# A change to a kernel

A Trainium2 kernel in raw Bass. Each change is traced through the code before it is run; then its result is given, and at the end why.

## The inputs

From the reference program:

~~~python
kernel_name = 'mk_cond_seq_d2_seqx_r4_7f09a1'
~~~

The reference program's inputs, by name, type and shape:

~~~text
x: float32 [4, 512, 256]
cond_2048: float32 [4, 512]
mask_BxS_ff1: float32 [4, 512]
L0_cond_pos: float32 [512, 1, 32]
L0_cond_rms_w: float32 [256]
L0_cond_w_cond: float32 [512, 512]
L0_cond_w_qkv: float32 [256, 768]
L0_cond_w_out: float32 [256, 256]
L1_cond_norm_w: float32 [256]
L1_cond_norm_b: float32 [256]
L1_cond_q_w: float32 [256, 256]
L1_cond_q_b: float32 [256]
L1_cond_k_w: float32 [256, 256]
L1_cond_k_b: float32 [256]
L1_cond_v_w: float32 [256, 256]
L1_cond_v_b: float32 [256]
L1_cond_emb_w: float32 [512, 512]
L1_cond_emb_b: float32 [512]
L1_cond_sb_norm_w: float32 [256]
L1_cond_sb_norm_b: float32 [256]
L1_cond_out_w: float32 [256, 256]
L1_cond_out_b: float32 [256]
~~~

## The kernel

This version passes the check below. Parts that the changes do not touch are left out, as marked.

~~~python
from contextlib import ExitStack
import concourse.bass as bass
from concourse import mybir
F32 = mybir.dt.float32
F16 = mybir.dt.float16
BF16 = mybir.dt.bfloat16
ALU = mybir.AluOpType
ACT = mybir.ActivationFunctionType
AX = mybir.AxisListType
P = 128
B, S, C, H = 4, 512, 256, 16
DH = C // H
HALF = DH // 2
TPB = S // P
NT = B * TPB
CT = C // P
COND = 2 * C
KC = COND // P
G = 4
NG = H // G
KT = TPB
W = DH + 1
W32 = 32
# ... lines 24 to 29 stand in the diff
NA, ND = 4, 3
SLOTS = 4
SHIFTS = 3
VALUES = 3
KEY_TILE = (("score", 1), ("score", 2), ("shift", 1), ("shift", 2), ("max", 1), ("pieces", None), ("output", None),
# ... lines 35 to 38 left out
LAST = B - 1
# ... lines 40 to 45 left out
def turn(kind, b):
    return ("turn", kind, b, 0), ("turn", kind, b, 1)
def qk(layer, b, *chunks):
    return tuple(("qk", layer, b, i) for i in chunks)
def v(layer, b):
    return ("v", layer, b, 0), ("v", layer, b, 1)
def y(layer, b):
    return ("y", layer, b, 0), ("y", layer, b, 1)
# ... lines 54 to 57 left out
def one(pair):
    return ((pair[0],), (pair[1],))
PIECES = {
    0: ((), qk(0, 3, 1), (), ()),
    1: (qk(0, 3, 2), (), qk(0, 3, 3), ()),
    2: ((("embed", 0),), (), (("embed", 1),), ()),
    3: ((("embed", 2),), (), (("embed", 3),), ()),
# ... lines 65 to 77 stand in the diff
PIECES[26] = (*one(turn("f1", 1)), (), ())
PIECES[27] = ((), (), y(1, 1)[:1], ())
PIECES[28] = ((), (), (), y(1, 1)[1:])
PIECES[30] = (*one(turn("f1", 2)), (), ())
# ... lines 82 to 89 stand in the diff
EARLY = (NG - 1) * G * DH
FIRST_BUSY = 14
LAST_BUSY = (10, 4)
PIECES = spread(PIECES)
OPENING = (
    some(("modulate",)) + (("busy", 6),) + some(*turn("p0", 0)) + (("busy", 6),) + some(*qk(0, 0, 0, 1, 2, 3))
    + some(*v(0, 0)[:1], *turn("p0", 1), *v(0, 0)[1:], *qk(0, 1, 0, 1, 2, 3), *v(0, 1), *turn("p0", 2)) + (("busy", 3),)
    + maxima(0, 0, 1, 0, 3) + some(*qk(0, 2, 0))
    + maxima(0, 0, 2) + maxima(0, 1, 1, 0) + some(*qk(0, 2, 1))
    + maxima(0, 1, 3, 2) + maxima(0, 2, 1) + some(*qk(0, 2, 2))
    + maxima(0, 2, 0, 3, 2) + some(*qk(0, 2, 3))
    + maxima(0, 3, 1, 0, 3) + some(*v(0, 2)[:1])
    + maxima(0, 3, 2) + maxima(1, 0, 1, 0) + some(*v(0, 2)[1:]) + (("maxima", 0),)
    + maxima(1, 0, 3, 2) + maxima(1, 1, 1) + some(*turn("p0", 3))
    + maxima(1, 1, 0, 3, 2) + some(*qk(0, 3, 0))
    + maxima(1, 2, 1, 0, 3, 2)
)
ROW_SCORES = {(0, 0): ((1, 3),), (0, 1): ((2, 0), (2, 1)), (0, 2): ((2, 2),), (0, 3): ((2, 3),)}
for _s in range(1, GROUPS - 2):
# ... lines 109 to 119 stand in the diff
        ("f0", 3), ("p1", 3), ("f1", 0), ("f1", 1), ("f1", 2), ("f1", 3)]
NORMAL = [u for u in USES if u[0] != "f0"]
def exists(group):
    return 0 <= group < GROUPS
def row_scores(s, k):
    return ROW_SCORES.get((s, k), ())
def key_tile(s, k):
    for op, h in KEY_TILE:
        if op in ("score", "shift"):
            yield op, s, k, h
        if op == "max":
            for n, j in row_scores(s, k):
                yield op, n, j, h
        if op == "pieces":
            if (s, k) in STATISTICS:
# ... lines 135 to 142 stand in the diff
            yield (op, s, k - 1) if k else (op, s - 1, KT - 1)
def order():
    yield from OPENING
    for s in range(GROUPS):
        for k in range(KT):
            yield from key_tile(s, k)
def places():
    a, d = {}, {}
    for entry in order():
# ... lines 152 to 156 left out
        if op in ("max", "output"):
            d[entry] = len(d)
        if op == "piece":
            ring = d if entry[1][0] in ("y", "modulate", "embed") or entry[1][:2] == ("turn", "f1") else a
            ring[entry[1]] = len(ring)
    return a, d
A, D = places()
# ... lines 164 to 167 left out
def maxed(s):
    return D["max", s, KT - 1, MAXED[-1]] + 1
def turned(use):
    return (D if use[0] == "f1" else A)[("turn",) + use + (CT - 1,)] + 1
def await_turned(engine, q, use):
    engine.wait_ge(q.d_made if use[0] == "f1" else q.a_made, turned(use))
def await_read(engine, q, use):
    kind, b = USES[use]
    layer = int(kind[1])
    if kind[0] == "p":
# ... lines 178 to 183 stand in the diff
    else:
        engine.wait_ge(q.shift_made, dve_shifts(n))
def dve_shifts(n):
    return n + 1 - len([i for i in POOL_SHIFTS if i <= n])
def pair(p):
    return range(2 * p, 2 * p + 2)
def columns(p):
    return slice(2 * p * P, (2 * p + 2) * P)
def last_normal(m):
    return m.XN[(len(NORMAL) - 1) % 2]
def sum_bank(m, t):
    return m.d_banks[t] if t < ND else m.ACC
def last_tokens(m):
    return m.xT[(len(USES) - 1) % 2]
# ... lines 198 to 201 left out
def build(nc, x, condT, mask, tables, vecs, w_cond, w_qkv, w_out, w_qkv1, v_b, emb_w, out_w, out_b, out):
# ... lines 203 to 206 left out
    with ExitStack() as ctx:
        def sb(name, shape, dt=F32):
            return ctx.enter_context(nc.sbuf_tensor(name, shape, dt))
        bank = [ctx.enter_context(nc.psum_tensor(f"bank{i}", [P, 512], F32))[:, :] for i in range(8)]
        m.a_banks, m.d_banks, m.ACC = bank[0:NA], bank[NA:NA + ND], bank[NA + ND]
        m.X = sb("X", [P, NT, C])
        m.O = [sb(f"O{i}", [P, TPB, C]) for i in range(2)]
        m.XN = [sb(f"XN{i}", [P, TPB, C]) for i in range(2)]
        m.xT = [sb(f"xT{i}", [P, CT, 512]) for i in range(2)]
# ... lines 216 to 221 stand in the diff
        m.kx0 = sb("kx0", [P, P], F16)
        m.idle = sb("idle", [P, 512], F16)
        m.shift = [sb(f"shift{i}", [P, 2, 512], F16) for i in range(SHIFTS)]
        m.row_max = [sb(f"row_max{i}", [P, 2, 2, KT]) for i in range(2)]
        m.neg_max = [sb(f"neg_max{i}", [P, 2, 2, 2, KT], F16) for i in range(2)]
        m.shift_rows = [sb(f"shift_rows{i}", [G * 2 * KT, P], F16) for i in range(2)]
        m.scaled = sb("scaled", [P, 2, 2, KT])
        m.masked = [sb(f"masked{i}", [P, 512], BF16) for i in range(ND)]
        m.inv_sum = sb("inv_sum", [P, KT, G, 1])
        m.mask_bias = sb("mask_bias", [P, B, 512])
        m.mask_row = sb("mask_row", [B, S])
        m.mask_part = [sb(f"mask_part{i}", [B, S], F16) for i in range(2)]
        m.wqkv = [sb(f"wqkv{i}", [P, CT, 3 * C]) for i in range(2)]
        m.wo = [sb(f"wo{i}", [P, CT, C]) for i in range(2)]
# ... lines 236 to 242 left out
        m.mod0_scale = sb("mod0_scale", [P, CT, B])
        m.mod0_shift = sb("mod0_shift", [P, CT, B])
        m.mod1 = sb("mod1", [P, 2, CT, B])
        m.last_mod = sb("last_mod", [P, 2, CT, 1])
# ... lines 247 to 251 left out
        m.moments = {kind: sb(f"moments_{kind}", [P, NT, 2]) for kind in ("p0", "p1", "f1")}
# ... lines 253 to 257 left out
        m.rstd = {kind: sb(f"rstd_{kind}", [P, NT]) for kind in ("p0", "p1", "f1")}
        m.tables = sb("tables", [P, 4, 512])
        m.cos, m.sin = [m.tables[:, i, :] for i in range(2)], [m.tables[:, 2 + i, :] for i in range(2)]
# ... lines 261 to 271 stand in the diff
        q.a_done = sem("a_done")
        q.d_made = sem("d_made")
# ... lines 274 to 279 stand in the diff
        q.pool_high = sem("pool_high")
        q.inv_made = sem("inv_made")
        q.xn_made = sem("xn_made")
        q.xn0_made = sem("xn0_made")
        q.part_pool = sem("part_pool")
        q.part_dve = sem("part_dve")
# ... lines 286 to 305 left out
        q.ident_made = sem("ident_made")
# ... lines 307 to 329 left out
        q.w1_in = sem("w1_in")
        q.emb_in = sem("emb_in")
        q.tables_in = sem("tables_in")
# ... lines 333 to 338 stand in the diff
        block = ctx.enter_context(nc.Block())
        @block.tensor
        def _(pe):
# ... lines 342 to 352 left out
        def _(sp):
            sync(sp, m, q)
def a_bank(m, place):
# ... lines 356 to 363 stand in the diff
def tensor(nc, pe, m, q):
    def a_free(place):
        if place >= NA:
            pe.wait_ge(q.a_done, place - NA + 1)
        return a_bank(m, place)
    def d_free(place):
        if place >= ND:
            pe.wait_ge(q.d_done, place - ND + 1)
        return d_bank(m, place)
    def score(s, k, h):
        slot, keys = s % SLOTS, slice(k * P, (k + 1) * P)
        i, rows = half(h)
        bank = a_free(A["score", s, k, h])
        nc.tensor.matmul(bank, m.k_s[slot][rows, i, keys], m.q_s[slot][rows, i, :], start=True, stop=False)
    def shift(s, k, h):
        layer, b = s // (B * NG), s // NG % B
# ... lines 380 to 386 left out
        nc.tensor.matmul(a_bank(m, A["score", s, k, h]), keys, m.shift[s % SHIFTS][rows, i, :],
                         start=False, stop=True).then_inc(q.a_made, 1)
    def row_score(n, k, h):
        slot, queries = n % SLOTS, slice(k * P, (k + 1) * P)
# ... lines 391 to 393 left out
        bank = d_free(D["max", n, k, h])
        nc.tensor.matmul(bank, m.q_s[slot][rows, i, queries], m.k_s[slot][rows, i, :],
                         start=True, stop=True).then_inc(q.d_made, 1)
    def values(s, k):
        pu, g = divmod(s, NG)
        if k == 0:
            if s:
                pe.wait_ge(q.acc_copied, s)
# ... lines 402 to 404 left out
            if g == 0 and pu < B:
                pe.wait_ge(q.a_done, A["v", 0, pu, 1] + 1)
            elif g == 0:
                pe.wait_ge(q.v_made, KT * (pu - B + 1))
        pe.wait_ge(q.a_done, scored(s, k))
        for h in range(G):
            last = nc.tensor.matmul(m.ACC[W32 * h:W32 * h + W, :], m.v_aug[pu % VALUES][:, k, G * g + h, :],
                                    m.probs[k][:, h, :], start=(k == 0), stop=(k == KT - 1),
                                    tile_position=(0, W32 * h), skip_group_check=True)
        last.then_inc(q.values_done, 1)
    def turn_shift(n):
        bank = a_free(A["shift", n]).bitcast(F16)
        await_shift(pe, q, n)
        nc.tensor.transpose(bank[0:G * 2 * KT, 0:P], m.neg_max[n % 2][:, :, :, :, :].rearrange("p a l i q -> p (a l i q)"),
                            m.ident16[:, :]).then_inc(q.a_made, 1)
    def turn_output(s):
        bank = d_free(D["output", s])
        pe.wait_ge(q.acc_copied, s + 1)
        for t in range(KT):
            last = nc.tensor.transpose(bank[:, t * P:(t + 1) * P], m.oT[:, t * P:(t + 1) * P], m.ident[:, :])
        last.then_inc(q.d_made, 1)
# ... lines 426 to 444 stand in the diff
    def queries_keys(piece):
        _, layer, b, i = piece
        use = USES.index((("p0", "p1")[layer], b))
        bank = a_free(A[piece])
        if i == 0:
            pe.wait_ge((q.w0_in, q.w1_in)[layer], 16)
            pe.wait_ge(q.a_done, turned(USES[use]))
        for k in range(CT):
            last = nc.tensor.matmul(bank, m.wqkv[layer][:, k, i * P:(i + 1) * P], m.xT[use % 2][:, k, :],
                                    start=(k == 0), stop=(k == CT - 1))
        last.then_inc(q.a_made, 1)
    def token_values(piece):
        _, layer, b, j = piece
        use = USES.index((("p0", "p1")[layer], b))
        bank = a_free(A[piece])
        for t in range(2):
            at = slice((2 * j + t) * P, (2 * j + t + 1) * P)
            for k in range(CT):
                last = nc.tensor.matmul(bank[:, t * C:(t + 1) * C], m.xT[use % 2][:, k, at],
                                        m.wqkv[layer][:, k, 2 * C:3 * C], start=(k == 0), stop=(k == CT - 1))
        last.then_inc(q.a_made, 1)
    def tokens_out(piece):
        _, layer, b, j = piece
        use = USES.index((("f0", "f1")[layer], b))
        bank = d_free(D[piece])
        if j == 0:
            pe.wait_ge(q.late_in, 64)
# ... lines 472 to 478 stand in the diff
                last = nc.tensor.matmul(bank[:, t * C:(t + 1) * C], m.xT[use % 2][:, k, at], m.wo[layer][:, k, :],
                                        start=(k == 0), stop=(k == CT - 1))
        last.then_inc(q.d_made, 1)
    def conditioning(piece, vector, chunks):
        bank = d_free(D[piece])
# ... lines 484 to 491 left out
    def last_batch():
        values(GROUPS - 1, KT - 1)
        pe.wait_ge(q.d_done, len(D))
        for p in range(PAIRS):
            pe.wait_ge(q.last_copied, p + 1)
            for t in pair(p):
                last = nc.tensor.transpose(m.d_banks[p][:, t % 2 * P:(t % 2 + 1) * P], m.oT[:, t * P:(t + 1) * P],
# ... lines 499 to 515 left out
    def last_products(p, k):
        pe.wait_ge(q.last_silu, CT * p + k + 1)
# ... lines 518 to 524 left out
    for op, *at in order():
# ... lines 526 to 539 left out
        if op == "piece":
            piece, = at
            if piece[0] == "turn":
                turn_tokens(piece)
            if piece[0] == "qk":
# ... lines 545 to 558 left out
def scalar(act, m, q):
    def made(place):
        act.wait_ge(q.a_made, place + 1)
        return a_bank(m, place)
    def exponential(s, k, h):
        bank = made(A["score", s, k, h])
        if s and h == SCORED[0]:
            act.wait_ge(q.values_done, KT * (s - 1) + k + 1)
        act.activation(m.probs[k][:, h, :], bank, ACT.Exp, scale=1.0 if s >= B * NG else float(DH) ** -0.5)\
# ... lines 568 to 575 stand in the diff
        if n >= 2:
            act.wait_ge(q.shift_in[(n - 2) % SHIFTS], 32 * ((n - 2) // SHIFTS + 1))
        act.activation(m.shift_rows[n % 2][:, :], bank[0:G * 2 * KT, 0:P], ACT.Copy).then_inc(q.a_done, 1)
    def tokens(piece):
        _, kind, b, h = piece
        use = USES.index((kind, b))
        if use >= 2 and kind != "f1":
            await_read(act, q, use - 2)
        to = m.xT[use % 2][:, h, :]
        if kind == "f1":
            act.wait_ge(q.d_done, D[piece] + 1)
            if b:
                act.wait_ge(q.silu_made, CT * (b - 1) + h + 1)
            act.activation(m.tanh[h], m.halved[h], ACT.Tanh).then_inc(q.tanh_made, 1)
            return
        bank = made(A[piece])
        if kind == "p0":
            act.wait_ge(q.d_done, D["modulate",] + 1)
# ... lines 594 to 601 stand in the diff
    def queries_keys(piece):
        _, layer, b, i = piece
        pu, side = B * layer + b, i // 2
        bank = made(A[piece])
        if pu == 2:
            act.wait_ge(q.rope_dve, 6 * (side + 1))
        if pu >= 3:
            act.wait_ge(q.part_pool, 4 * (pu - 3) + 2 * (side + 1))
        if layer:
            at = (K_B if side else Q_B) + i % 2
            act.activation(m.plain[pu % 2][side][:, i % 2, :], bank, ACT.Identity, bias=m.vecs[:, at:at + 1])\
                .then_inc(q.a_done, 1)
        else:
            act.activation(m.plain[pu % 2][side][:, i % 2, :], bank, ACT.Copy).then_inc(q.a_done, 1)
    def token_values(piece):
        _, layer, b, j = piece
        pu = B * layer + b
        bank = made(A[piece])
        if layer:
            if b and j == 0:
                act.wait_ge(q.v_made, KT * b)
            for t in range(2):
                at = MASK + TPB * b + 2 * j + t
                act.activation(m.v_tmp[:, 2 * j + t, :], bank[:, t * C:(t + 1) * C], ACT.Copy,
                               scale=m.vecs[:, at:at + 1]).then_inc((q.v_half, q.a_done)[t], 1)
        else:
            if pu >= VALUES:
                act.wait_ge(q.values_done, KT * NG * (pu - VALUES + 1))
            act.activation(m.v_aug[pu % VALUES][:, 2 * j:2 * j + 2, :, 0:DH].rearrange("p t h d -> p (t h) d"),
                           bank.rearrange("p (n d) -> p n d", d=DH), ACT.Copy).then_inc(q.a_done, 1)
    def last_batch():
        act.wait_ge(q.values_done, KT * GROUPS)
        act.wait_ge(q.d_made, D["output", GROUPS - 2] + 1)
        for p in range(PAIRS):
            act.activation(m.oT[:, columns(p)], m.ACC[:, columns(p)], ACT.Copy).then_inc(q.last_copied, 1)
# ... lines 637 to 639 left out
        await_read(act, q, len(USES) - 3)
# ... lines 641 to 651 left out
    for op, *at in order():
# ... lines 653 to 658 left out
        if op == "piece":
            piece, = at
            if piece == ("qk", 0, 0, 2):
                act.wait_ge(q.rstd0_made, 2)
                for t in range(TPB):
                    act.activation(m.XN[1][:, t, :], m.X[:, TPB + t, :], ACT.Copy,
                                   scale=m.rstd["p0"][:, TPB + t:TPB + t + 1]).then_inc(q.xn_made, 1)
# ... lines 666 to 671 left out
            if piece in HIGH_BEHIND:
                i = HIGH_BEHIND.index(piece)
                act.wait_ge(q.rope_dve, 3 * i + 3)
                act.activation(m.parts[:, 0, i, :], m.roped[0][i % 2][:, :], ACT.Copy).then_inc(q.high_made, 1)
    last_batch()
def normal_tile(engine, m, kind, src, to, t, at):
    if kind == "p0":
        return engine.tensor_scalar(to[:, t, :], src[:, t, :], m.rstd[kind][:, at:at + 1], None, ALU.mult)
    return engine.tensor_scalar(to[:, t, :], src[:, t, :], m.moments[kind][:, at, 0:1], m.rstd[kind][:, at:at + 1],
                                ALU.subtract, ALU.mult)
def vector(dve, m, q):
# ... lines 683 to 689 left out
    def maximum(n, k, h):
        bank = made(D["max", n, k, h])
        if k == 0 and n >= 2:
            await_shift(dve, q, n - 2)
        to = m.row_max[n % 2][:, h % 2, h // 2, k:k + 1]
        layer, b = n // (B * NG), n // NG % B
        if layer:
            if b == 0:
                dve.wait_ge(q.mask_step, 1)
            dve.tensor_tensor_reduce(m.masked[D["max", n, k, h] % ND][:, :], bank, m.mask_bias[:, b, :], 1.0, LOWEST, ALU.add, ALU.max, to)\
               .then_inc(q.d_done, 1)
        else:
            dve.tensor_reduce(to, bank, AX.X, ALU.max).then_inc(q.d_done, 1)
    def negate(n):
        dve.wait_ge(q.d_done, maxed(n))
        if n >= 2:
            dve.wait_ge(q.a_made, A["shift", n - 2] + 1)
        high, low = m.neg_max[n % 2][:, :, 0, :, :], m.neg_max[n % 2][:, :, 1, :, :]
        row_max = m.row_max[n % 2][:, :, :, :]
        dve.tensor_scalar(high, row_max, -1.0 / UNIT, None, ALU.mult).then_inc(q.shift_high, 1)
# ... lines 710 to 723 stand in the diff
        dve.tensor_tensor(m.O[pu % 2][:, :, g * G * DH:(g + 1) * G * DH].rearrange("p t (h d) -> p t h d", d=DH),
                          bank[:, :, :, 0:DH], m.inv_sum[:, :, :, :].broadcast_to([P, KT, G, DH]), ALU.mult)\
           .then_inc(q.d_done, 1)
    def statistics(kind, b, src, t0, tiles):
        for t in range(t0, t0 + tiles):
            stat(dve.bn_stats(m.stats[:, TPB * b + t, :], src(t)))
# ... lines 730 to 733 left out
    def residual(piece):
        _, layer, b, j = piece
        bank = made(D[piece])
        t = TPB * b + 2 * j
        to = m.X[:, t:t + 2, :]
        if layer:
            dve.wait_ge(q.bias_added, b + 1)
        else:
            dve.wait_ge(q.xn_made, TPB * max(b, 1))
        dve.tensor_tensor(to, bank.rearrange("p (t c) -> p t c", c=C), to, ALU.add).then_inc(q.d_done, 1)
    def take_statistics(kind, b, j):
        if kind == "p1":
            dve.wait_ge(q.d_done, D["y", 0, b, j] + 1)
            statistics(kind, b, lambda t: m.X[:, TPB * b + t, :], 2 * j, 2)
        else:
            dve.wait_ge(q.d_done, D["output", NG * (B + b) + NG - 1] + 1)
            statistics(kind, b, lambda t: m.O[b % 2][:, t, :], 0, TPB)
        if j != 0:
            aggregate(kind, b)
    def opening():
# ... lines 754 to 759 left out
        for t in range(TPB):
            normal_tile(dve, m, "p0", m.X[:, 0:TPB, :], m.XN[0], t, t).then_inc(q.xn0_made, 1)
# ... lines 762 to 775 left out
    def token_statistics(n, b0, b1):
# ... lines 777 to 786 left out
        dve.tensor_tensor(m.spread[:, t0:t1], mean, mean, ALU.mult).then_inc(q.p0_spread, 1)
# ... lines 788 to 790 left out
    def rope_begin(i):
        side, two = divmod(i, 2)
        x, z = m.roped[0][i % 2], m.roped[1][i % 2]
        dve.wait_ge(q.a_done, A["qk", 0, 0, 2 * side + 1] + 1)
        if i >= 2:
            dve.wait_ge(q.part_dve, i - 1)
        dve.tensor_tensor(x[:, :], m.plain[0][side][:, two, :], m.cos[two], ALU.mult).then_inc(q.rope_dve, 1)
        dve.tensor_tensor(z[:, :], m.plain[0][side][:, 1 - two, :], m.sin[two], ALU.mult).then_inc(q.rope_dve, 1)
        dve.wait_ge(q.rope_dve, 3 * i + 2)
        dve.tensor_tensor(x[:, :], x[:, :], z[:, :], ALU.add if two else ALU.subtract).then_inc(q.rope_dve, 1)
    def rope_end(i):
        dve.wait_ge(q.high_made, i + 1)
        dve.tensor_tensor(m.parts[:, 1, i, :], m.roped[0][i % 2][:, :], m.parts[:, 0, i, :], ALU.subtract)\
           .then_inc(q.part_dve, 1)
    def modulate():
        bank = made(D["modulate",])[:, 0:KC * B].rearrange("p (k b) -> p k b", b=B)
        dve.wait_ge(q.vecs_in, 16)
        for h in range(CT):
            dve.tensor_scalar(m.mod0_scale[:, h, :], bank[:, h, :], 1.0, m.vecs[:, RMS_W + h:RMS_W + h + 1],
                              ALU.add, ALU.mult).then_inc(q.mod_made, 1)
        dve.tensor_copy(m.mod0_shift[:, :, :], bank[:, CT:2 * CT, :]).then_inc(q.d_done, 1)
    def halve(piece):
        _, _, b, h = piece
        bank = made(D[piece])
        dve.wait_ge(q.mod1_step, 8)
        dve.wait_ge(q.part_pool, 4 * (B - 1))
        if b:
            dve.wait_ge(q.silu_made, CT * (b - 1) + h + 1)
        dve.tensor_scalar(m.halved[h], bank, m.mod1[:, 0, h, b:b + 1], m.mod1[:, 1, h, b:b + 1], ALU.mult, ALU.add)\
           .then_inc(q.d_done, 1)
    def embed(piece):
        c = piece[1]
        bank = made(D[piece])
        dve.tensor_scalar(m.e[:, c, :], bank[:, c * B:(c + 1) * B], 0.5, m.vecs[:, EMB_B + c:EMB_B + c + 1],
                          ALU.mult, ALU.add).then_inc(q.d_done, 1)
    def last_batch():
        O = m.O[LAST % 2]
# ... lines 828 to 833 left out
        def output_statistics(p):
# ... lines 835 to 837 left out
            dve.wait_ge(q.d_done, D["output", GROUPS - 2] + 1)
# ... lines 839 to 845 left out
        def moments(p):
# ... lines 847 to 850 left out
            at = slice(2 * p, 2 * p + 2)
# ... lines 852 to 854 left out
        def normal(p):
            dve.wait_ge(q.last_rstd, p + 1)
            for t in pair(p):
                dve.tensor_scalar(last_normal(m)[:, t, :], O[:, t, :], m.last_moments[:, t, 0:1],
                                  m.last_rstd[:, t:t + 1], ALU.subtract, ALU.mult).then_inc(q.last_normal, 1)
# ... lines 860 to 862 left out
        await_turned(dve, q, NORMAL[-3])
# ... lines 864 to 867 left out
        for t in range(TPB):
            to = m.X[:, TPB * LAST + t, :]
            dve.wait_ge(q.last_sum, t + 1)
            dve.tensor_tensor(to, sum_bank(m, t)[:, 0:C], to, ALU.add).then_inc(q.last_added, 1)
    opening()
    for op, *at in order():
        if op == "max":
            maximum(*at)
# ... lines 876 to 881 stand in the diff
                dve.wait_ge(q.d_done, D["output", GROUPS - 2] + 1)
                for t in range(TPB):
                    dve.bn_stats(m.last_stats[:, t, 0, :], m.O[LAST % 2][:, t, 0:EARLY]).then_inc(q.last_step, 1)
        if op == "statistics":
            take_statistics(*at)
        if op == "piece":
# ... lines 888 to 890 left out
            if piece[:2] == ("turn", "f1"):
# ... lines 892 to 895 left out
def silu_ready(engine, q, piece):
    _, _, b, h = piece
    use = USES.index(("f1", b))
    engine.wait_ge(q.tanh_made, CT * b + h + 1)
    await_read(engine, q, use - 2)
    return use % 2, h
def gpsimd(pool, m, q):
    def normal(kind, b):
        n = NORMAL.index((kind, b))
        if kind == "p0":
            pool.wait_ge(q.rstd0_made, b + 1)
        if n >= 2:
            await_turned(pool, q, NORMAL[n - 2])
        src = m.O[b % 2] if kind == "f1" else m.X[:, TPB * b:TPB * b + TPB, :]
        for t in range(TPB):
            normal_tile(pool, m, kind, src, m.XN[n % 2], t, TPB * b + t).then_inc(q.xn_made, 1)
    def rstd(kind, b):
        n = (0 if kind == "p1" else B) + b
        at = slice(TPB * b, TPB * b + TPB)
        order = [("p1", i) for i in range(B)] + [("f1", i) for i in range(B)]
        pool.wait_ge(q.moments_made, TPB * (moments_order.index((kind, b)) + 1))
        done = rstd_order.index((kind, b))
        if done:
            pool.wait_ge(q.rstd_step, 2 * done)
        pool.tensor_scalar(m.spread[:, at], m.moments[kind][:, at, 1], 1e-5, None, ALU.add).then_inc(q.rstd_step, 1)
# ... lines 921 to 936 stand in the diff
        x, z = m.roped[0][0], m.roped[1][0]
        pool.wait_ge(q.a_done, A["qk", 0, b, 2 * side + 1] + 1)
        pool.wait_ge(q.part_dve, 4)
        if n:
            pool.wait_ge(q.part_pool, n)
        pool.tensor_tensor(x[:, :], m.plain[b % 2][side][:, two, :], m.cos[two], ALU.mult).then_inc(q.rope_pool, 1)
        pool.tensor_tensor(z[:, :], m.plain[b % 2][side][:, 1 - two, :], m.sin[two], ALU.mult).then_inc(q.rope_pool, 1)
# ... lines 944 to 953 stand in the diff
        pool.wait_ge(q.v_half, 2 * b + j + 1)
        if j == 0:
            pool.wait_ge(q.values_done, KT * NG * (pu - VALUES + 1))
        for t in (2 * j, 2 * j + 1):
            at = MASK + TPB * b + t
            n = TPB * b + t
            if n:
                pool.wait_ge(q.v_made, n)
            pool.tensor_scalar(m.v_bias[:, :], m.vb_row[:, :], m.vecs[:, at:at + 1], None, ALU.mult)\
                .then_inc(q.bias_step, 1)
            pool.wait_ge(q.bias_step, n + 1)
# ... lines 965 to 970 stand in the diff
            moments_order.append(tuple(at[:2]))
    rstd_order = [u for u in NORMAL if u[0] != "p0"]
    pool.memset(m.minus_half[:, :], -0.5).then_inc(q.ident_made, 1)
    pool.memset(m.ident[:, :], 0.0).then_inc(q.ident_made, 1)
    pool.wait_ge(q.ident_made, 2)
    pool.affine_select(out=m.ident[:, :], in_=m.ident[:, :], compare_op=ALU.not_equal, fill=1.0, base=0,
                       pattern=[[-1, P]], channel_multiplier=1).then_inc(q.ident_made, 1)
    pool.wait_ge(q.ident_made, 3)
    pool.tensor_copy(m.ident16[:, :], m.ident[:, :]).then_inc(q.ident_made, 1)
    for t in m.shift:
        pool.memset(t[:, :, :], UNIT).then_inc(q.consts_made, 1)
    for t in m.v_aug:
        pool.memset(t[:, :, :, DH:W], 1.0).then_inc(q.ones_made, 1)
    for n in range(B):
        at = slice(TPB * n, TPB * n + TPB)
        if n == B - 1:
            pool.wait_ge(q.part_dve, 4)
# ... lines 988 to 995 left out
    pool.tensor_tensor(m.es[:, :, :], m.es[:, :, :], m.condT[:, :, :], ALU.mult).then_inc(q.es_step, 1)
    for b in range(1, B):
        for i in range(4):
# ... lines 999 to 1004 stand in the diff
            pool.tensor_scalar(m.mask_bias[:, :, :], m.mask_bias[:, :, :], -1.0, MASK_VALUE, ALU.add, ALU.mult)\
                .then_inc(q.mask_step, 1)
            pool.tensor_scalar(m.mask_row[:, :], m.mask_row[:, :], -1.0, MASK_VALUE / UNIT, ALU.add, ALU.mult)\
# ... lines 1008 to 1013 left out
    def modulation():
        pool.wait_ge(q.d_done, D["embed", KC - 1] + 1)
        for h in range(CT):
            for n, at in enumerate((SBN_W, SBN_B)):
                pool.tensor_scalar(m.mod1[:, n, h, :], m.e[:, h, :], 1.0, m.vecs[:, at + h:at + h + 1],
                                   ALU.add, ALU.mult).then_inc(q.mod1_step, 1)
        pool.wait_ge(q.mod1_step, 4)
        pool.tensor_tensor(m.mod1[:, 1, :, :], m.mod1[:, 1, :, :], m.e[:, CT:2 * CT, :], ALU.add)\
            .then_inc(q.mod1_step, 1)
        pool.wait_ge(q.mod1_step, 5)
        pool.tensor_copy(m.last_mod[:, :, :, :], m.mod1[:, :, :, LAST:B]).then_inc(q.mod1_step, 1)
        pool.wait_ge(q.mod1_step, 6)
        for n in range(2):
            pool.tensor_scalar(m.mod1[:, n, :, :], m.mod1[:, n, :, :], 0.5, None, ALU.mult).then_inc(q.mod1_step, 1)
# ... lines 1028 to 1033 stand in the diff
            .then_inc(q.bias_added, 1)
        if b:
            add_bias(b - 1, 1)
# ... lines 1037 to 1042 stand in the diff
        project(b)
    add_bias(LAST, 1)
    def negate(n):
        i = POOL_SHIFTS.index(n)
        pool.wait_ge(q.d_done, maxed(n))
        pool.wait_ge(q.a_made, A["shift", n - 2] + 1)
        if i:
            pool.wait_ge(q.pool_shift, i)
        high, low = m.neg_max[n % 2][:, :, 0, :, :], m.neg_max[n % 2][:, :, 1, :, :]
        pool.tensor_scalar(m.scaled[:, :, :, :], m.row_max[n % 2][:, :, :, :], -1.0 / UNIT, None, ALU.mult)\
            .then_inc(q.pool_high, 1)
        pool.wait_ge(q.pool_high, 2 * i + 1)
        pool.tensor_copy(high, m.scaled[:, :, :, :]).then_inc(q.pool_high, 1)
        pool.wait_ge(q.pool_high, 2 * i + 2)
        pool.tensor_tensor(low, m.scaled[:, :, :, :], high, ALU.subtract).then_inc(q.pool_shift, 1)
    for b in range(LAST):
        negate(NG * (B + b) + 6)
        rstd("f1", b)
        normal("f1", b)
        negate(NG * (B + b) + 7)
        for h in range(CT):
            i, h = silu_ready(pool, q, ("turn", "f1", b, h))
            pool.tensor_scalar(m.tanh[h], m.tanh[h], 1.0, None, ALU.add).then_inc(q.tanh_step, 1)
            pool.wait_ge(q.tanh_step, CT * b + h + 1)
            pool.tensor_tensor(m.xT[i][:, h, :], m.tanh[h], m.halved[h], ALU.mult).then_inc(q.silu_made, 1)
        for n in (NG * (B + b) + 8, NG * (B + b) + 9):
            if n in POOL_SHIFTS:
                negate(n)
    for p in range(PAIRS):
        at = slice(2 * p, 2 * p + 2)
# ... lines 1073 to 1094 stand in the diff
                sp.wait_ge(made, i + 1)
# ... lines 1096 to 1107 stand in the diff
    def load(n, to, parts_of):
        pu, g = divmod(n, NG)
        sp.dma_start(to[n % SLOTS][:, :, :], parts_of[pu, G * g:G * (g + 1)]
                     .rearrange("(i a) l u d t -> (a l u d) i t", a=2)).then_inc(q.operands_in[n % SLOTS], 16)
# ... lines 1112 to 1118 stand in the diff
        load_keys(n)
    def shift(n):
        sp.wait_ge(q.a_done, A["shift", n] + 1)
        if n >= SHIFTS:
            sp.wait_ge(q.a_done, scored(n - SHIFTS, KT - 1))
# ... lines 1124 to 1129 stand in the diff
        sp.dma_start(m.out[b, 2 * j * P:(2 * j + 2) * P, :].rearrange("(t p) c -> p t c", p=P), m.X[:, t:t + 2, :])\
            .then_inc(q.y_out, 16)
    sp.dma_start(m.condT[:, :, :], m.in_condT).then_inc(q.cond_in, 16)
    load_x(0)
    sp.dma_start(m.vecs[:, :], m.in_vecs).then_inc(q.vecs_in, 16)
    sp.wait_ge(q.x_in[0], 16)
    load_x(1)
    for i in range(4):
        sp.dma_start(m.tables[:, i, :], m.in_tables[i].unsqueeze(0).broadcast_to([H, HALF, S])).then_inc(q.tables_in, 16)
    for b in range(2, B):
        load_x(b)
    sp.dma_start(m.wo[0][:, :, :], m.in_wo).then_inc(q.late_in, 16)
    sp.dma_start(m.mask_bias[:, :, :], m.mask.rearrange("b t -> (b t)").partition_broadcast(P)).then_inc(q.mask_in, 16)
    sp.dma_start(m.mask_row[:, :], m.mask).then_inc(q.mask_in, 16)
    sp.dma_start(m.wqkv[1][:, :, :], m.in_wqkv1).then_inc(q.w1_in, 16)
    sp.dma_start(m.wo[1][:, :, :], m.in_wo1).then_inc(q.late_in, 16)
    sp.dma_start(m.vb_row[:, :], m.v_b.partition_broadcast(P)).then_inc(q.late_in, 16)
    sp.dma_start(m.ob_row[:, :], m.out_b.partition_broadcast(P)).then_inc(q.late_in, 16)
    sp.wait_ge(q.d_made, D["modulate",] + 1)
    sp.dma_start(m.wc[:, :, :], m.emb_w).then_inc(q.emb_in, 16)
    first_parts()
    for n in range(1, 3):
        operands(n)
# ... lines 1153 to 1164 stand in the diff
                for part in range(2):
                    row = ROWS * a + 2 + part
                    sp.dma_start(m.kx[row:row + 1, :, :], m.mask_part[part][:, :]).then_inc(q.mask_rows, 16)
        if s in OUT_AT:
            for j in range(2):
                output(OUT_AT[s], j)
    for t, tiles in ((0, 2), (2, 1), (3, 1)):
        sp.wait_ge(q.last_added, t + tiles)
        at = TPB * LAST + t
        sp.dma_start(m.out[LAST, t * P:(t + tiles) * P, :].rearrange("(t p) c -> p t c", p=P), m.X[:, at:at + tiles, :])\
            .then_inc(q.y_out, 16)
    sp.wait_ge(q.y_out, 16 * (2 * LAST + 3))
def kernel(**inputs):
# ... lines 1178 to 1187 left out
    angles = i["L0_cond_pos"].reshape(S, 2, HALF, 2).transpose(3, 1, 2, 0)
# ... lines 1189 to 1209 left out
~~~

## The check

Each version is built for the chip and then run in the instruction-level simulator with its race detector on. The run must end, and the outputs must be finite and agree with the reference within bounds. A version can fail by a data race, a semaphore race, a deadlock, NaN or inf, wrong values, a read of memory that it has not written, or a refusal by the build. The simulator fills memory that was never written with NaN and refuses most reads of bytes that still belong to an earlier tile.

## Change 1, to the kernel above

~~~diff
--- before.py
+++ after.py
@@ -24,6 +24,7 @@
 ROWS = 2 * 2 * DH
 LAYERS = 2
 GROUPS = LAYERS * B * NG
+LAYER = B * NG
 UNIT = 64.0
 MASK_VALUE = 1e6
 LOWEST = -3e38
@@ -65,13 +66,13 @@
     4: (v(0, 3)[:1], (), (), ()),
 }
 for _b in range(B):
-    _s = 5 + NG * _b
+    _s = 6 + NG * _b
     _other = v(0, 3)[1:] if _b == 0 else v(1, _b - 1)[1:]
-    PIECES[_s] = (turn("f0", _b), (), *one(y(0, _b)))
-    PIECES[_s + 1] = (_other, (), (), ())
-    PIECES[_s + 2] = (turn("p1", _b), qk(1, _b, 0), qk(1, _b, 1), qk(1, _b, 2))
-    PIECES[_s + 3] = (qk(1, _b, 3), (), v(1, _b)[:1], ())
-PIECES[20] = (qk(1, LAST, 3), (), v(1, LAST)[:1], v(1, LAST)[1:])
+    PIECES[_s] = (*one(y(0, _b)), _other, ())
+    PIECES[_s + 1] = ((), (), turn("p1", _b), qk(1, _b, 0))
+    PIECES[_s + 2] = (*one(qk(1, _b, 1, 2)), qk(1, _b, 3), ())
+    PIECES[_s + 3] = (v(1, _b)[:1], (), (), ())
+PIECES[21] = (v(1, LAST)[:1], (), v(1, LAST)[1:], ())
 PIECES[22] = (*one(turn("f1", 0)), (), ())
 PIECES[23] = ((), (), y(1, 0)[:1], ())
 PIECES[24] = ((), (), (), y(1, 0)[1:])
@@ -82,8 +83,8 @@
 PIECES[31] = ((), *one(y(1, 2)), ())
 STATISTICS = {}
 for _b in range(B):
-    STATISTICS[5 + NG * _b, 3] = ("p1", _b, 0)
-    STATISTICS[6 + NG * _b, 0] = ("p1", _b, 1)
+    STATISTICS[6 + NG * _b, 1] = ("p1", _b, 0)
+    STATISTICS[6 + NG * _b, 2] = ("p1", _b, 1)
 for _b in range(B - 1):
     STATISTICS[20 + NG * _b, 3] = ("f1", _b, None)
 PAIRS = TPB // 2
@@ -109,11 +110,6 @@
     ROW_SCORES.update({(_s, k): ((_s + 2, k),) for k in range(KT)})
 TURNED = 1
 POOL_SHIFTS = list(range(22, GROUPS))
-PARTS_AT = {-1: ((1, 0), (1, 1)), 0: ((1, 2), (1, 3)), 2: ((2, 0), (2, 1)), 3: ((2, 2), (2, 3)),
-            5: ((3, 0), (3, 1)), 6: ((3, 2), (3, 3))}
-for _b in range(B):
-    PARTS_AT[8 + NG * _b] = ((B + _b, 0), (B + _b, 1))
-    PARTS_AT[9 + NG * _b] = ((B + _b, 2), (B + _b, 3))
 HIGH_BEHIND = [("qk", 0, 0, 2), ("turn", "p0", 1, 0), ("turn", "p0", 1, 1), ("v", 0, 0, 1)]
 OUT_AT = {25: 0, 29: 1, 32: 2}
 USES = [("p0", 0), ("p0", 1), ("p0", 2), ("p0", 3), ("f0", 0), ("p1", 0), ("f0", 1), ("p1", 1), ("f0", 2), ("p1", 2),
@@ -135,8 +131,10 @@
                 yield ("statistics",) + STATISTICS[s, k]
             for piece in PIECES.get((s, k), ()):
                 yield "piece", piece
-        if op == "output" and k == 2 and s:
+        if op == "output" and k == 2 and s > LAYER:
             yield op, s - 1
+        if op == "output" and k == 3 and 0 < s <= LAYER:
+            yield "sums", s - 1
         if op == "maxima" and k == TURNED and exists(s + 1):
             yield op, s + 1
         if op == "values" and (s or k):
@@ -178,6 +176,12 @@
         engine.wait_ge(q.a_made, max(A["v", layer, b, 1], A["qk", layer, b, 3]) + 1)
     else:
         engine.wait_ge(q.d_made, D["y", layer, b, 1] + 1)
+def group_out(s):
+    return 16 * G * (s + 1)
+def chunk_rows(g):
+    return slice(G * DH * (g % 2), G * DH * (g % 2 + 1))
+def normalised(b, c):
+    return CT * b + c + 1
 def await_shift(engine, q, n):
     if n in POOL_SHIFTS:
         engine.wait_ge(q.pool_shift, POOL_SHIFTS.index(n) + 1)
@@ -216,6 +220,7 @@
         m.q_s = [sb(f"q_s{i}", [P, 2, 512], F16) for i in range(SLOTS)]
         m.k_s = [sb(f"k_s{i}", [P, 2, 512], F16) for i in range(SLOTS)]
         m.v_aug = [sb(f"v_aug{i}", [P, KT, H, W]) for i in range(VALUES)]
+        m.raw = [t[:, :, :].rearrange("p t c -> p (t c)").rearrange("p (k n) -> p k n", k=CT) for t in m.O]
         m.probs = [sb(f"probs{i}", [P, G, 512]) for i in range(KT)]
         m.oT = sb("oT", [P, 512])
         m.kx = sb("kx", [P, B, 512], F16)
@@ -261,11 +266,14 @@
         m.halved, m.tanh = [m.tables[:, i, :] for i in range(2)], [m.tables[:, 2 + i, :] for i in range(2)]
         m.plain = [[sb(f"plain{u}{i}", [P, 2, 512]) for i in range(2)] for u in range(2)]
         m.roped = [[sb(f"roped{e}{i}", [P, 512]) for i in range(2)] for e in range(2)]
+        m.inverse = [m.roped[0][1], m.roped[1][1]]
+        m.sums = sb("sums", [P, KT * G])
         m.parts = sb("parts", [P, 2, 4, 512], F16)
         m.v_tmp = sb("v_tmp", [P, TPB, C])
         m.v_bias = sb("v_bias", [P, C])
         m.q_dram = nc.dram_tensor("q_parts", [LAYERS * B, H, 2, 2, DH, S], F16, kind="Internal").ap()
         m.k_dram = nc.dram_tensor("k_parts", [LAYERS * B, H, 2, 2, DH, S], F16, kind="Internal").ap()
+        m.inv_dram = nc.dram_tensor("inverses", [B * NG, G, S], F32, kind="Internal").ap()
         def sem(name):
             return ctx.enter_context(nc.semaphore(name))
         q.a_made = sem("a_made")
@@ -274,6 +282,11 @@
         q.d_done = sem("d_done")
         q.values_done = sem("values_done")
         q.acc_copied = sem("acc_copied")
+        q.output_out = sem("output_out")
+        q.sums_in = sem("sums_in")
+        q.inv_out = sem("inv_out")
+        q.inv_in = [sem(f"inv_in{i}") for i in range(CT)]
+        q.divided = sem("divided")
         q.shift_high = sem("shift_high")
         q.shift_made = sem("shift_made")
         q.pool_shift = sem("pool_shift")
@@ -333,6 +346,7 @@
         q.mask_in = sem("mask_in")
         q.late_in = sem("late_in")
         q.x_in = [sem(f"x_in{b}") for b in range(B)]
+        q.first_out = [sem(f"first_out{i}") for i in range(4)]
         q.parts_out = [sem(f"parts_out{i}") for i in range(4)]
         q.operands_in = [sem(f"operands_in{i}") for i in range(SLOTS)]
         q.shift_in = [sem(f"shift_in{i}") for i in range(SHIFTS)]
@@ -356,8 +370,11 @@
     return m.a_banks[place % NA]
 def d_bank(m, place):
     return m.d_banks[place % ND]
-def chunk_out(pu):
-    return 64 * (pu + 1)
+def await_parts(engine, q, pu, i):
+    if pu:
+        engine.wait_ge(q.parts_out[i], 64 * pu)
+    else:
+        engine.wait_ge(q.first_out[i], 64)
 def half(h):
     i, a = divmod(h, 2)
     return i, slice(ROWS * a, ROWS * (a + 1))
@@ -426,19 +443,15 @@
     def turn_tokens(piece):
         _, kind, b, h = piece
         bank = d_free(D[piece]) if kind == "f1" else a_free(A[piece])
-        if kind == "f0":
-            pe.wait_ge(q.d_done, D["output", NG * b + NG - 1] + 1)
-            src = m.O[b % 2]
-        else:
-            n = NORMAL.index((kind, b))
-            src = m.XN[n % 2]
-            if h == 0 and n == 0:
-                pe.wait_ge(q.ident_made, 4)
-                pe.wait_ge(q.xn0_made, TPB)
-            elif h == 0 and n == len(NORMAL) - 1:
-                pe.wait_ge(q.xn0_made, 2 * TPB)
-            elif h == 0:
-                pe.wait_ge(q.xn_made, TPB * n)
+        n = NORMAL.index((kind, b))
+        src = m.XN[n % 2]
+        if h == 0 and n == 0:
+            pe.wait_ge(q.ident_made, 4)
+            pe.wait_ge(q.xn0_made, TPB)
+        elif h == 0 and n == len(NORMAL) - 1:
+            pe.wait_ge(q.xn0_made, 2 * TPB)
+        elif h == 0:
+            pe.wait_ge(q.xn_made, TPB * n)
         for t in range(TPB):
             last = nc.tensor.transpose(bank[:, t * P:(t + 1) * P], src[:, t, h * P:(h + 1) * P], m.ident[:, :])
         last.then_inc(q.d_made if kind == "f1" else q.a_made, 1)
@@ -472,7 +485,7 @@
             if layer:
                 pe.wait_ge(q.silu_made, CT * (b + 1))
             else:
-                pe.wait_ge(q.a_done, turned(USES[use]))
+                pe.wait_ge(q.divided, normalised(b, CT - 1))
         for t in range(2):
             at = slice((2 * j + t) * P, (2 * j + t + 1) * P)
             for k in range(CT):
@@ -568,8 +581,11 @@
             .then_inc(q.a_done, 1)
     def copy_output(s):
         act.wait_ge(q.values_done, KT * (s + 1))
-        if s:
+        if s > LAYER:
             act.wait_ge(q.d_made, D["output", s - 1] + 1)
+        elif s:
+            act.wait_ge(q.output_out, group_out(s - 1))
+            act.wait_ge(q.sums_in, 16 * s)
         act.activation(m.oT[:, :], m.ACC, ACT.Copy).then_inc(q.acc_copied, 1)
     def copy_shift(n):
         bank = made(A["shift", n]).bitcast(F16)
@@ -594,8 +610,6 @@
             act.wait_ge(q.mod_made, CT)
             act.activation(to, bank, ACT.Identity, bias=m.mod0_shift[:, h, b:b + 1], scale=m.mod0_scale[:, h, b:b + 1])\
                 .then_inc(q.a_done, 1)
-        if kind == "f0":
-            act.activation(to, bank, ACT.Copy).then_inc(q.a_done, 1)
         if kind == "p1":
             act.activation(to, bank, ACT.Identity, bias=m.vecs[:, NORM_B + h:NORM_B + h + 1],
                            scale=m.vecs[:, NORM_W + h:NORM_W + h + 1]).then_inc(q.a_done, 1)
@@ -710,14 +724,21 @@
         dve.wait_ge(q.shift_high, dve_shifts(n))
         dve.scalar_tensor_tensor(low, row_max, -1.0 / UNIT, high, ALU.mult, ALU.subtract)\
            .then_inc(q.shift_made, 1)
+    def invert(s):
+        dve.wait_ge(q.sums_in, 16 * (s + 1))
+        if s:
+            dve.wait_ge(q.inv_out, 16 * s)
+        dve.reciprocal(m.inv_sum[:, :, :, :].rearrange("p t h w -> p (t h w)"), m.sums[:, :]).then_inc(q.inv_made, 1)
     def write_output(s):
         pu, g = divmod(s, NG)
         bank = made(D["output", s]).rearrange("p (t h w) -> p t h w", t=KT, h=G)
-        if g == 0 and 2 <= pu < B + 2:
-            dve.wait_ge(q.a_made, turned(("f0", pu - 2)))
+        if s == LAYER:
+            dve.wait_ge(q.inv_out, 16 * LAYER)
+        if g == 0 and pu < B + 2:
+            dve.wait_ge(q.divided, normalised(pu - 2, CT - 1))
         if g == 0 and pu >= B + 2:
             dve.wait_ge(q.xn_made, TPB * NORMAL.index(("f1", pu - 2 - B)))
-        if s:
+        if s > LAYER:
             dve.wait_ge(q.d_done, D["output", s - 1] + 1)
         dve.reciprocal(m.inv_sum[:, :, :, :], bank[:, :, :, DH:DH + 1]).then_inc(q.inv_made, 1)
         dve.wait_ge(q.inv_made, s + 1)
@@ -876,6 +897,8 @@
             n, j, h = at
             if (j, h) == (KT - 1, MAXED[-1]) and n not in POOL_SHIFTS:
                 negate(n)
+        if op == "sums":
+            invert(*at)
         if op == "output":
             write_output(*at)
             if at[0] == GROUPS - 2:
@@ -921,16 +944,21 @@
         pool.wait_ge(q.rstd_step, 2 * done + 1)
         pool.tensor_tensor(m.rstd[kind][:, at], m.spread[:, at], m.minus_half[:, at], ALU.pow).then_inc(q.rstd_step, 1)
         pool.wait_ge(q.rstd_step, 2 * done + 2)
+    def send_parts(pu, i):
+        send_part(pool, m, q, pu, i, 0)
+        pool.wait_ge(q.part_pool, 4 * (pu - 1) + i + 1)
+        send_part(pool, m, q, pu, i, 1)
     def split(pu, i):
         side, c = divmod(i, 2)
         layer, b = divmod(pu, B)
         n = 4 * (pu - 1) + i
         pool.wait_ge(q.a_done, A["qk", layer, b, i] + 1)
-        pool.wait_ge(q.parts_out[i], chunk_out(pu - 1))
+        await_parts(pool, q, pu - 1, i)
         pool.tensor_copy(m.parts[:, 0, i, :], m.plain[pu % 2][side][:, c, :]).then_inc(q.rope_pool, 1)
         pool.wait_ge(q.rope_pool, 16 * (B - 1) + 4 * (pu - B) + i + 1)
         pool.tensor_tensor(m.parts[:, 1, i, :], m.plain[pu % 2][side][:, c, :], m.parts[:, 0, i, :], ALU.subtract)\
             .then_inc(q.part_pool, 1)
+        send_parts(pu, i)
     def rope(b, i):
         side, two = divmod(i, 2)
         n = 4 * (b - 1) + i
@@ -944,10 +972,11 @@
         pool.wait_ge(q.rope_pool, 4 * n + 2)
         pool.tensor_tensor(x[:, :], x[:, :], z[:, :], ALU.add if two else ALU.subtract).then_inc(q.rope_pool, 1)
         pool.wait_ge(q.rope_pool, 4 * n + 3)
-        pool.wait_ge(q.parts_out[i], chunk_out(b - 1))
+        await_parts(pool, q, b - 1, i)
         pool.tensor_copy(m.parts[:, 0, i, :], x[:, :]).then_inc(q.rope_pool, 1)
         pool.wait_ge(q.rope_pool, 4 * n + 4)
         pool.tensor_tensor(m.parts[:, 1, i, :], x[:, :], m.parts[:, 0, i, :], ALU.subtract).then_inc(q.part_pool, 1)
+        send_parts(b, i)
     def add_bias(b, j):
         pu = B + b
         pool.wait_ge(q.a_done, A["v", 1, b, j] + 1)
@@ -965,6 +994,13 @@
             pool.tensor_tensor(m.v_aug[pu % VALUES][:, t, :, 0:DH],
                                m.v_bias[:, :].rearrange("p (h d) -> p h d", d=DH),
                                m.v_tmp[:, t, :].rearrange("p (h d) -> p h d", d=DH), ALU.add).then_inc(q.v_made, 1)
+    def divide(b, c):
+        use = USES.index(("f0", b))
+        pool.wait_ge(q.output_out, group_out(NG * b + 2 * c + 1))
+        pool.wait_ge(q.inv_in[c], 32 * (b + 1))
+        await_read(pool, q, use - 2)
+        pool.tensor_tensor(m.xT[use % 2][:, c, :], m.raw[b % 2][:, c, :], m.inverse[c][:, :], ALU.mult)\
+            .then_inc(q.divided, 1)
     moments_order = []
     for op, *at in order():
         if op == "statistics" and at[2] != 0:
@@ -999,6 +1035,8 @@
             if b == 1 and i >= 2:
                 pool.wait_ge(q.shift_made, i - 1)
             rope(b, i)
+            if b == B - 1 and i in (1, 2):
+                divide(0, i - 1)
         if b == 1:
             pool.wait_ge(q.shift_made, 3)
             pool.wait_ge(q.mask_in, 32)
@@ -1028,6 +1066,8 @@
     def project(b):
         rstd("p1", b)
         normal("p1", b)
+        if b < LAST:
+            divide(b + 1, 0)
         at = m.X[:, TPB * b:TPB * b + TPB, :]
         pool.wait_ge(q.xn_made, TPB * NORMAL.index(("p1", b)))
         pool.tensor_tensor(at, at, m.ob_row[:, :].unsqueeze(1).broadcast_to([P, TPB, C]), ALU.add)\
@@ -1037,6 +1077,8 @@
         for i in range(4):
             split(B + b, i)
         add_bias(b, 0)
+        if b < LAST:
+            divide(b + 1, 1)
     pool.wait_ge(q.late_in, 64)
     modulation()
     for b in range(B):
@@ -1073,22 +1115,16 @@
         pool.wait_ge(q.last_spread, p + 1)
         pool.tensor_tensor(m.last_rstd[:, at], m.last_spread[:, at], m.minus_half[:, at], ALU.pow)\
             .then_inc(q.last_rstd, 1)
-def send_parts(engine, m, q, pu, i):
-    for part in range(2):
-        send_part(engine, m, q, pu, i, part)
 def send_part(engine, m, q, pu, i, part):
     layer = pu // B
     heads = slice(8 * (i % 2), 8 * (i % 2) + 8) if layer else slice(0, H)
     dims = slice(0, DH) if layer else slice(HALF * (i % 2), HALF * (i % 2) + HALF)
     for copy in range(2):
         to = m.k_dram[pu, heads, copy, part, dims, :] if i >= 2 else m.q_dram[pu, heads, part, copy, dims, :]
-        engine.dma_start(to, m.parts[:, part, i, :]).then_inc(q.parts_out[i], 16)
+        engine.dma_start(to, m.parts[:, part, i, :]).then_inc((q.parts_out if pu else q.first_out)[i], 16)
 def sync(sp, m, q):
     def load_x(b):
         sp.dma_start(m.X[:, b * TPB:(b + 1) * TPB, :], m.x[b].rearrange("(t p) c -> p t c", p=P)).then_inc(q.x_in[b], 16)
-    def parts(pu, i):
-        sp.wait_ge(q.part_pool, 4 * (pu - 1) + i + 1)
-        send_parts(sp, m, q, pu, i)
     def first_parts():
         for i in range(4):
             for part, made in ((0, q.high_made), (1, q.part_dve)):
@@ -1096,12 +1132,12 @@
                 send_part(sp, m, q, 0, i, part)
         load_queries(0)
         for i in (2, 3):
-            sp.wait_ge(q.parts_out[i], chunk_out(0))
+            await_parts(sp, q, 0, i)
         load_keys(0)
     def load_queries(n):
         if n == 0:
             for i in range(2):
-                sp.wait_ge(q.parts_out[i], chunk_out(0))
+                await_parts(sp, q, 0, i)
         load(n, m.q_s, m.q_dram)
     def load_keys(n):
         load(n, m.k_s, m.k_dram)
@@ -1112,7 +1148,7 @@
     def operands(n):
         pu, g = divmod(n, NG)
         for i in ((g // 2, 2 + g // 2) if pu >= B else range(4)):
-            sp.wait_ge(q.parts_out[i], chunk_out(pu))
+            await_parts(sp, q, pu, i)
         if n >= SLOTS:
             sp.wait_ge(q.a_done, scored(n - SLOTS, KT - 1))
         load_queries(n)
@@ -1124,6 +1160,30 @@
         for a in range(2):
             sp.dma_start(m.shift[n % SHIFTS][ROWS * a:ROWS * a + 2, :, :], m.shift_rows[n % 2][16 * a:16 * a + 16, :])\
                 .then_inc(q.shift_in[n % SHIFTS], 16)
+    def raw_output(s):
+        b, g = divmod(s, NG)
+        sp.wait_ge(q.acc_copied, s + 1)
+        if b >= 2:
+            sp.wait_ge(q.divided, normalised(b - 2, g // 2))
+        if s:
+            sp.wait_ge(q.inv_made, s)
+        sp.dma_start(m.sums[:, :], m.oT[DH::W32, :].rearrange("h (c n) -> h c n", n=KT * G)).then_inc(q.sums_in, 16)
+        first = chunk_rows(g).start
+        for h in range(G):
+            sp.dma_start(m.raw[b % 2][first + DH * h:first + DH * (h + 1), g // 2, :],
+                         m.oT[W32 * h:W32 * h + DH, :]).then_inc(q.output_out, 16)
+    def inverses_out(s):
+        sp.wait_ge(q.inv_made, s + 1)
+        sp.dma_start(m.inv_dram[s].rearrange("h (c n) -> (h c) n", n=KT * G),
+                     m.inv_sum[:, :, :, :].rearrange("p t h w -> p (t h w)")).then_inc(q.inv_out, 16)
+    def inverses_in(s):
+        b, g = divmod(s, NG)
+        sp.wait_ge(q.inv_out, 16 * (s + 1))
+        sp.wait_ge(q.part_dve, 4)
+        if g % 2 == 0 and b:
+            sp.wait_ge(q.divided, normalised(b - 1, g // 2))
+        sp.dma_start(m.inverse[g // 2][chunk_rows(g), :], m.inv_dram[s].unsqueeze(1).broadcast_to([G, DH, S]))\
+            .then_inc(q.inv_in[g // 2], 16)
     def output(b, j):
         sp.wait_ge(q.d_done, D["y", 1, b, j] + 1)
         t = TPB * b + 2 * j
@@ -1153,12 +1213,16 @@
     for s in range(-1, GROUPS + 2):
         if s == -1:
             sp.wait_ge(q.consts_made, SHIFTS)
+        if 0 < s <= LAYER:
+            raw_output(s - 1)
         if exists(s + 1):
             shift(s + 1)
         if s >= 0 and exists(s + 3):
             operands(s + 3)
-        for pu, i in PARTS_AT.get(s, ()):
-            parts(pu, i)
+        if 0 < s <= LAYER:
+            inverses_out(s - 1)
+        if 0 < s <= LAYER:
+            inverses_in(s - 1)
         if s == 2:
             sp.wait_ge(q.mask_step, 4)
             for a in range(2):
~~~

### Trace

1. The diff, hunk by hunk.
- `LAYER = B * NG` = 16 is new.
- PIECES now starts at 6 + 4b. The `("turn","f0",b)` pieces are gone, and the last batch's values move from PIECES[20] to PIECES[21].
- STATISTICS for p1 sit at (6+4b, 1) and (6+4b, 2).
- PARTS_AT is dropped.
- `order()` yields `"output"` only for s > 16 and `"sums"`, s-1 for 0 < s <= 16.
- New helpers are `group_out`, `chunk_rows`, `normalised` and, in place of `chunk_out`, `await_parts`.
- `m.raw` is a view of `m.O`; `m.inverse` aliases `roped[0][1]` and `roped[1][1]`; `m.sums` adds 64 bytes; `inv_dram` is new.
- New semaphores are output_out, sums_in, inv_out, inv_in[2], divided and first_out[4].
- `turn_tokens` loses its f0 branch; `tokens_out` waits on divided.
- `copy_output` waits on output_out and sums_in.
- DVE gains `invert`, and `write_output` gets new waits.
- Pool gains `send_parts` and `divide`.
- SP loses `parts` and gains `raw_output`, `inverses_out` and `inverses_in`.

2. Layout of the raw output. ACC and oT rows are 32h+d for values and 32h+16 for the sum. `m.raw[b % 2][first + DH * h:..., g // 2, :]` with `first` = 64(g%2) puts head 4g+h, dim d at channel 64g+16h+d, split by 128. That matches the channel-on-partition layout of `m.xT[:, c, :]`. O has 4·256 = 1024 elements per partition, so the view [P, 2, 512] fits.

3. Layout of the inverses. `m.oT[DH::W32, :]` names partitions 16, 48, 80, 112. Split as (c n) with n = 16, it gives 4·32·16 = 2048 elements, and `sums` is 128·16 = 2048. Row 32h+c holds queries 16c..16c+15. `inv_dram[s].rearrange("h (c n) -> (h c) n")` undoes exactly this, and the broadcast to [4, 16, 512] fills 64 rows. Values agree.

4. Is oT overwritten while the DMAs read it? `copy_output(s)` waits for `group_out(s - 1)` = 64s and `16 * s`. For s = 1 that is 64 and 16, for s = 16 it is 1024 and 256. No later group's DMAs can supply those counts, since `raw_output(s)` first waits `acc_copied, s + 1`. Ordered.

5. sums and inv_sum. `raw_output(s)` waits `inv_made, s` before rewriting sums; `invert(s)` waits `sums_in` 16(s+1) and `inv_out` 16s. `write_output(16)` waits `inv_out` 256 before its reciprocal. `inverses_in(s)` waits 16(s+1) for the DRAM bytes. Each reuse has its wait.

6. Is `roped[*][1]` still in use when the inverses arrive? Pool's rope uses `m.roped[0][0], m.roped[1][0]`. DVE's last odd rope and the ACT high copy precede `part_dve` 4, on which `inverses_in` waits. Reuse for b >= 1 waits `divided, normalised(b - 1, g // 2)` at even g, and odd g follows on the same issuing engine. Closed.

7. O and xT. `raw_output` for b >= 2 waits `normalised(b - 2, g // 2)`; `write_output(16)` waits 6 and `write_output(20)` waits 8. Pool's `divide` order (0,0),(0,1),(1,0)… makes the counts 1, 2, 3… as `normalised` assumes. f0 uses are 4, 6, 8, 10, all in xT[0]; `await_read(pool, q, use - 2)` waits for p0 2 or the preceding y. p1 uses go to xT[1]; for p1 0 the read waited on is v(0,3,1), placed at (6,2), ahead of the turn at (7,2).

8. Parts sent from Pool. `send_part(..., 0)` follows a wait on rope_pool covering parts[:,0]. The second send waits `part_pool, 4 * (pu - 1) + i + 1`, which is 1 for pu = 1, i = 0 and 32 for pu = 7, i = 3. Four DMAs of 16 give 64 per pu from pu = 1, as `await_parts` expects; batch 0 has its own first_out. The Trainium skill's DMA page says only the full increment proves landing, and every wait uses the full sum.

9. Do the early divides form a cycle? `divide(0, 0)` needs group 1's inverses (SP s = 2) and `divide(0, 1)` needs group 3's (SP s = 4). SP until then wants operands up to 7, i.e. parts of pu 1, sent before rope(3, ·). `divide(1, 1)` needs group 7 (SP s = 8) and v(1,0,0) at (9,0). `inverses_in(10)`, its first dependent on SP, comes at s = 11, and y(0,1) at (10,0) comes after everything that divide needs. No cycle.

10. The end of layer 1's projections on Pool. Program order is project(3), then `add_bias(LAST, 1)`, then the loop whose first call is `negate(NG * (B + b) + 6)` = negate(22). `add_bias(LAST, 1)` starts with `pool.wait_ge(q.a_done, A["v", 1, b, j] + 1)` for ("v",1,3,1). That piece was at (20, 3). Now `PIECES[21] = (v(1, LAST)[:1], (), v(1, LAST)[1:], ())` puts it at (21, 2).

11. Who needs negate(22), and when? `POOL_SHIFTS = list(range(22, GROUPS))`, so `await_shift(pe, q, 22)` waits `pool_shift, 1`. The order yields `("maxima", 22)` when s + 1 = 22 and k == TURNED, that is at (21, 1). PE's `turn_shift(22)` waits there for `pool_shift` >= 1, which only negate(22) produces.

12. Closing the loop. PE stands at (21,1) for pool_shift. Pool stands in `add_bias(3, 1)` for a_done past v(1,3,1). ACT increments a_done for that piece only after a_made reaches it, and PE issues that matmul at (21,2), behind the blocked wait. Can another negate supply pool_shift? DVE's is skipped with `n not in POOL_SHIFTS`, and Pool has no earlier call. In the old table (20,3) precedes (21,1), so the cycle did not exist.

13. Left-out lines: PE's branch for `"maxima"` and the body of `spread` are not printed. `A["shift", n]`, the name `TURNED`, and the (s, k) keys of `PIECES.get((s, k))` fit `turn_shift` at that entry and slot k of the table. Even a turn at any point before (21,2) blocks.

14. Other late places: qk(1,3,3) at (20,2) precedes (21,1), so split(7, 3) finishes. f1 statistics at (20,3) follow output 19 at (20,2). Neither adds a fault.

15. Weighing. The new buffers and DMA chains are covered by waits with matching counts. The moved value piece closes a circular wait PE → Pool → ACT → PE at group 21, independent of timing. The forecast is a deadlock, with a small reserve for the unprinted lines.

Verdict before the run: it deadlocks (chance of passing: 10 in 100).

### Result

The version deadlocked.

~~~text
DeadlockException: Deadlock detected!
simulate(): machine quiescent with 11 timeline(s) still parked — deadlock:
  Core 0: ACT waits for PE, PE waits for PL, PL waits for ACT.
  Core 0: ACT is stuck at I-5216 (EventSemaphore, just before kernel.py:594): a_made (Sem100) is 429 and must be >= 430. PE I-2840 (Matmult, kernel.py:435) would add 1, but PE is stuck at it; 178 more instructions would add to it.
  Core 0: PE is stuck at I-2840 (Matmult, kernel.py:435): pool_shift (Sem114) is 0 and must be >= 1. PL I-8034 (TensorTensor, kernel.py:1099) would add 1, but comes 8 instructions after I-8020, where PL is stuck; 9 more instructions would add to it.
  Core 0: PL is stuck at I-8020 (EventSemaphore, just before kernel.py:991): a_done (Sem101) is 429 and must be >= 433. ACT I-5217 (Activation, kernel.py:594) would add 1, but comes 1 instruction after I-5216, where ACT is stuck; 178 more instructions would add to it.
  Core 0: SP is stuck at I-8665 (EventSemaphore, just before kernel.py:1161): a_done (Sem101) is 429 and must be >= 430. ACT I-5217
~~~

## Trying a fix

Steps 10 to 12 found it: PE needs `pool_shift` 1, PL needs `a_done` 433, ACT needs `a_made` 430. The piece `("v", 1, 3, 1)` must precede `("maxima", 22)`; slot 1 of PIECES[21] does, because KEY_TILE lists pieces before maxima.

~~~diff
--- before.py
+++ after.py
@@ -73,5 +73,5 @@
     PIECES[_s + 2] = (*one(qk(1, _b, 1, 2)), qk(1, _b, 3), ())
     PIECES[_s + 3] = (v(1, _b)[:1], (), (), ())
-PIECES[21] = (v(1, LAST)[:1], (), v(1, LAST)[1:], ())
+PIECES[21] = (*one(v(1, LAST)), (), ())
 PIECES[22] = (*one(turn("f1", 0)), (), ())
 PIECES[23] = ((), (), y(1, 0)[:1], ())
~~~

PE now issues the second value piece in tile (21, 1) before it waits for `pool_shift`, so ACT can finish it, `add_bias(LAST, 1)` can end and `negate(22)` can run. Both rings take their places from the same order, so counts follow the move. The unprinted body of `spread` could still shift the piece, and the groups after 21 were never reached, so a hidden fault there is the main risk. Chance of passing: 77 in 100.

The patched version passed the check.

The run confirms that `("v", 1, 3, 1)` in slot 1 breaks the circle and that no fault behind it fails the check; the patched version was not run on a chip. The patch cures the fault: PE really issues the piece before the turn. It gives up the empty slot that the change left between the last two value pieces. The unprinted body of `spread`, named as a risk, did not undo the move.

## Why change 1 failed

The rule comes from the code and the message: a wait cannot be met by an increment queued behind an instruction that waits on it. Before the change, the value piece at (20, 3) stood ahead of the turn at (21, 1). A chip would hang too. The waits are real semaphore waits, and the Trainium skill's page on debugging hangs lists unsatisfiable waits as a cause.

The trace in hindsight. The forecast was right. Steps 10 to 12 decided it.

Step 8 is false in "32 for pu = 7, i = 3": `4 * (pu - 1) + i + 1` gives 28. The count still matches the code's waits, so the deadlock is unaffected.

Step 13 rested on the left-out `"maxima"` branch and `spread`. The results bear its reading out: PE was stuck at that transpose, and the patched version passed with the piece moved one slot earlier.

To carry over. When a piece moves later in an interleaved order, compare its new slot with every PE entry that waits on an engine. Then check whether that engine's program waits for the moved piece, directly or through another engine, before it makes the increment.
